# A change to a kernel

A Trainium2 kernel in raw Bass. Each change is traced through the code before it is run; then its result is given, and at the end why.

## The inputs

From the reference program:

~~~python
kernel_name = 'mk_gps_d1_gnn_r32_e59c22'
~~~

The reference program's inputs, by name, type and shape:

~~~text
x: float32 [50000, 256]
src: int32 [50000]
dst: int32 [50000]
edge_attr_64: float32 [50000, 64]
L0_gnn_W_edge: float32 [64, 64]
L0_gnn_W_n2m: float32 [128, 256]
L0_gnn_Wq: float32 [128, 128]
L0_gnn_bq: float32 [128]
L0_gnn_Wk: float32 [128, 128]
L0_gnn_bk: float32 [128]
L0_gnn_Wv: float32 [128, 128]
L0_gnn_bv: float32 [128]
L0_gnn_We: float32 [128, 64]
L0_gnn_Wskip: float32 [128, 128]
L0_gnn_bskip: float32 [128]
L0_gnn_Wbeta: float32 [1, 384]
L0_gnn_W_m2n: float32 [256, 128]
L0_mix_wq: float32 [256, 256]
L0_mix_bq: float32 [256]
L0_mix_wk: float32 [256, 256]
L0_mix_bk: float32 [256]
L0_mix_wv: float32 [256, 256]
L0_mix_bv: float32 [256]
L0_mix_wo: float32 [256, 256]
L0_mix_bo: float32 [256]
L0_ffn_weight: float32 [256, 256]
L0_ffn_bias: float32 [256]
~~~

## The kernel

This version passes the check below. Parts that the changes do not touch are left out, as marked.

~~~python
from contextlib import ExitStack
import concourse.bass as bass
from concourse import mybir
F32 = mybir.dt.float32
F32R = mybir.dt.float32r
BF16 = mybir.dt.bfloat16
I32 = mybir.dt.int32
ALU = mybir.AluOpType
ACT = mybir.ActivationFunctionType
AX_X = mybir.AxisListType.X
P = 128
N, D = 50000, 256
E, R = 50000, 64
C, H = 128, 4
# ... lines 15 to 18 left out
T = 4
U = T * P
NU = -(-N // U)
LAST = N - U
# ... lines 23 to 32 left out
    def __init__(self, i, k, total, cycle=2, apart=None):
        self.i, self.k, self.total, self.cycle, self.apart = i, k, total, cycle, apart
        self.j = cycle * i + k
        self.s = k % 2
        self.static = isinstance(i, int)
    def slot(self, n):
        return self.k % n
    def back(self, n):
        k = (self.k - n) % self.cycle
        return Step(self.i + (self.k - n - k) // self.cycle, k, self.total, self.cycle, self.apart)
    def ahead(self, n):
        return self.back(-n)
    def wait_count(self, eng, semaphore, value):
        wait = eng.wait_ge(semaphore, value)
        if self.apart is not None:
            wait.then_inc(self.apart, 1)
    def valid(self):
        return not self.static or 0 <= self.j < self.total
    def last(self):
        return self.static and self.j == self.total - 1
    def wait(self, eng, semaphore, per_step=1):
        self.wait_count(eng, semaphore, (self.j + 1) * per_step)
    def wait_free(self, eng, semaphore, per_step=1, slots=2):
        if not self.static or self.j >= slots:
            self.wait_count(eng, semaphore, (self.j - slots + 1) * per_step)
    def wait_dma(self, eng, slot_semaphores, dmas=1):
        n = len(slot_semaphores)
        uses = self.i * (self.cycle // n) + self.k // n + 1
        self.wait_count(eng, slot_semaphores[self.slot(n)], uses * (16 * dmas))
    def wait_dma_free(self, eng, slot_semaphores, dmas=1):
        n = len(slot_semaphores)
        if not self.static or self.j >= n:
            uses = self.i * (self.cycle // n) + self.k // n
            self.wait_count(eng, slot_semaphores[self.slot(n)], uses * (16 * dmas))
def sweep(eng, total, lead, lag, body, cycle=2, apart=None, reach=1):
    head = -(-lead // cycle) * cycle
    end = (total - 1 - reach) // cycle * cycle
    for j in range(head):
        body(Step(j // cycle, j % cycle, total, cycle, apart))
    with eng.Fori(head // cycle, end // cycle) as i:
        for k in range(cycle):
            body(Step(i, k, total, cycle, apart))
    for j in range(end, total + lag):
        body(Step(j // cycle, j % cycle, total, cycle, apart))
# ... lines 77 to 89 left out
        first = LAST if u == NU - 1 else u * U
# ... lines 91 to 94 left out
class Split:
    def __init__(self, t, name, shape):
        self.high, self.low = t.sb(name + "_high", shape, F32R), t.sb(name + "_low", shape, F32R)
    def fill(self, nc, dve, frm, semaphore, done):
        nc.vector.tensor_copy(self.high[:], frm).then_inc(semaphore, 1)
        dve.wait_ge(semaphore, done + 1)
        nc.vector.tensor_tensor(self.low[:], frm, self.high[:], ALU.subtract).then_inc(semaphore, 1)
def split_matmul(nc, out, lhs, rhs, cols, row, start, stop):
    nc.tensor.matmul(out, lhs.low[cols], rhs.high[row], start=start, stop=False)
    nc.tensor.matmul(out, lhs.high[cols], rhs.low[row], start=False, stop=False)
    return nc.tensor.matmul(out, lhs.high[cols], rhs.high[row], start=False, stop=stop)
class Tools:
# ... lines 107 to 109 left out
    def sb(self, name, shape, dt=F32):
        return self.ctx.enter_context(self.nc.sbuf_tensor(name, shape, dt))
    def psum(self, name, shape, dt=F32):
        return self.ctx.enter_context(self.nc.psum_tensor(name, shape, dt))
    def sem(self, name):
        semaphore = self.ctx.enter_context(self.nc.semaphore(name))
# ... lines 116 to 126 left out
    def sems(self, *names):
        return [self.sem(n) for n in names]
    def slots(self, name, n=2):
# ... lines 130 to 136 left out
def setup(nc, A, K):
    with ExitStack() as ctx:
# ... lines 139 to 166 left out
        psB = t.psum("setup_psB", [P, 512])
# ... lines 168 to 170 left out
        psF = t.psum("setup_psF", [P, 512])
        psG = t.psum("setup_psG", [P, 512])
        psH = t.psum("setup_psH", [P, 512])
        weights_in, index_in, edges_filled, const_set, const_done = t.sems(
            "weights_in", "index_in", "edges_filled", "const_set", "const_done")
# ... lines 176 to 183 stand in the diff
            (wedge_nat[:], A["L0_gnn_W_edge"]),
            (m2n_nat[:], A["L0_gnn_W_m2n"].rearrange("(c p) m -> p c m", c=DC)),
# ... lines 186 to 210 left out
        with nc.Block() as block:
# ... lines 212 to 267 left out
            def _(dve):
# ... lines 269 to 303 left out
                for r in range(1, 3):
                    to = b_sum[:, 1] if r == 1 else K.b_parts[:]
                    dve.wait_ge(parts, 6 + r)
                    nc.vector.scalar_tensor_tensor(out=to, in0=b_part[:, r], scalar=K.ident[0:3, r:r + 1],
                                                   in1=b_sum[:, r - 1], op0=ALU.mult, op1=ALU.add).then_inc(parts, 1)
                K.mixq.fill(nc, dve, mixq[:], split, 0)
                K.mixk.fill(nc, dve, mixk[:], split, 2)
# ... lines 311 to 316 stand in the diff
            def _(pe):
                pe.wait_ge(const_done, 1)
                pe.wait_ge(rows_ready, 1)
                for f, ps in ((src_f[:], psE), (dst_f[:, 1:U + 1], psF), (row_f[:], psG)):
# ... lines 321 to 342 left out
            def _(act):
# ... lines 344 to 351 stand in the diff
def row_of(v):
    return v.rearrange("(a n) -> a n", a=1)
def project(nc, A, K):
    with ExitStack() as ctx:
        t = Tools(nc, ctx)
        xt = [t.sb(f"pj_x{s}", [P, T, D]) for s in range(4)]
        xn = [t.sb(f"pj_xn{s}", [P, T, D]) for s in range(2)]
        bn = [t.sb(f"pj_bn{s}", [P, T, 6]) for s in range(2)]
        mv = [t.sb(f"pj_mv{s}", [P, T, 2]) for s in range(2)]
        ve = [t.sb(f"pj_ve{s}", [P, T]) for s in range(2)]
        mr = [t.sb(f"pj_mr{s}", [P, T, 2]) for s in range(2)]
# ... lines 363 to 365 left out
        pos = [t.sb(f"pj_pos{s}", [P, 2 * T], I32) for s in range(4)]
        psT = [t.psum(f"pj_psT{c}", [P, U]) for c in range(DC)]
        psM = [t.psum(f"pj_psM{s}", [P, U]) for s in range(2)]
        psP = [t.psum(f"pj_psP{n}", [P, 4 * C]) for n in range(T)]
        x_in, tabs_out = t.slots("pj_x_in", 4), t.slots("pj_tabs_out")
        pos_out, pos_done = K.project_pos_out, t.sem("pj_pos_done")
# ... lines 372 to 383 left out
                def body(st):
                    if st.static and st.j == 0:
                        load(st)
                        load(st.ahead(1))
                    if st.ahead(2).valid():
                        load(st.ahead(2))
                    done = st.back(5)
                    if done.valid():
                        done.wait(sp, p_added, T)
                        if done.last():
                            done.back(1).wait_dma(sp, tabs_out, 3)
                        for tab, lo, hi in ((K.kv_tab, 0, 2 * C), (K.q_tab, 2 * C, 3 * C), (K.skip_tab, 3 * C, 4 * C)):
                            sp.dma_start(tiles(tab, done), pr[done.s][:, :, lo:hi]).then_inc(tabs_out[done.s], 16)
# ... lines 397 to 524 left out
        xn = [t.sb(f"at_xn{s}", [P, T, D + 1]) for s in range(6)]
        mr = [t.sb(f"at_mr{s}", [P, T, 2]) for s in range(2)]
        xnT = [Split(t, f"at_xnT{s}", [P, DC, U]) for s in range(2)]
        z1 = [t.sb(f"at_z1{s}", [P, T, D]) for s in range(2)]
        ex = [t.sb(f"at_ex{s}", [P, T, D]) for s in range(2)]
        phi = [t.sb(f"at_phi{s}", [P, T, D]) for s in range(2)]
# ... lines 531 to 606 left out
                def body(st):
                    if st.valid():
                        gather(st)
# ... lines 610 to 892 left out
        psG = t.psum("ro_psG", [P, DC, D])
# ... lines 894 to 948 left out
def aggregate(nc, A, K):
    with ExitStack() as ctx:
        t = Tools(nc, ctx)
        vj = [t.sb(f"ag_vj{s}", [P, T, C]) for s in range(4)]
# ... lines 953 to 959 stand in the diff
        psW = [t.psum(f"ag_psW{s}", [P, U]) for s in range(2)]
        psG = [t.psum(f"ag_psG{s}", [P, U]) for s in range(2)]
        psR = [t.psum(f"ag_psR{s}", [P, T, C]) for s in range(2)]
        vj_in, wg_in, rows_out = t.slots("ag_vj_in", 4), t.slots("ag_wg_in", 4), t.slots("ag_rows_out", 4)
        v_turned, v_copied, w_spread, msg_done, run_done, run_turned, rows_done, pos_done = t.sems(
            "ag_v_turned", "ag_v_copied", "ag_w_spread", "ag_msg_done", "ag_run_done", "ag_run_turned",
            "ag_rows_done", "ag_pos_done")
        pos_out = K.aggregate_pos_out
        with nc.Block() as block:
            @block.sync
            def _(sp):
                def load(st):
# ... lines 972 to 974 left out
                    st.wait_free(sp, w_spread, slots=4)
# ... lines 976 to 978 left out
                def body(st):
                    if st.static and st.j == 0:
                        load(st)
# ... lines 982 to 995 stand in the diff
            def _(pe):
                def body(st):
                    if st.valid():
                        st.wait_dma(pe, vj_in)
                        st.wait_free(pe, v_copied)
# ... lines 1001 to 1019 stand in the diff
                    if st.valid():
# ... lines 1021 to 1038 stand in the diff
                        nc.vector.tensor_tensor(msg[st.s][:], vT[st.s][:], psW[st.s][:], ALU.mult).then_inc(msg_done, 1)
# ... lines 1040 to 1053 stand in the diff
            def _(pool):
                def body(st):
                    st.wait(pool, pos_done)
                    if st.last():
                        st.back(1).wait_dma(pool, pos_out, T // 2)
                    scatter_positions(nc, K, pos[st.slot(4)], range(T // 2, T), pos_out[st.slot(4)])
                sweep(pool, NU, 2, 0, body, cycle=4, apart=K.pool_waits)
# ... lines 1061 to 1063 left out
def combine(nc, A, K):
    HT = 2
    with ExitStack() as ctx:
        t = Tools(nc, ctx)
        def two(name, shape, dt=F32):
            return [t.sb(f"cb_{name}{s}", shape, dt) for s in range(2)]
        def two_split(name, shape):
            return [Split(t, f"cb_{name}{s}", shape) for s in range(2)]
        xt = [t.sb(f"cb_x{s}", [P, HT, D]) for s in range(8)]
        ax = [t.sb(f"cb_ax{s}", [P, HT, 2, C]) for s in range(8)]
        mr, xn = two("mr", [P, HT * 2]), two("xn", [P, HT, D])
        xnT, qnT, xmT = [two_split(n, [P, DC, HT * P]) for n in ("xnT", "qnT", "xmT")]
        qnF = two("qnF", [P, DC, HT * P])
# ... lines 1077 to 1085 stand in the diff
        psN = t.psum("cb_psN", [P, DC, HT * P])
        psO = t.psum("cb_psO", [P, HT * P])
        psF = t.psum("cb_psF", [P, HT, D])
        psM = t.psum("cb_psM", [P, DC, HT * P])
        psY = t.psum("cb_psY", [P, HT, D])
# ... lines 1091 to 1097 stand in the diff
            @block.sync
            def _(sp):
                def load(st):
                    slot = st.slot(8)
                    st.wait_free(sp, S["x1"], slots=8)
# ... lines 1103 to 1111 left out
                def body(st):
                    if st.static and st.j == 0:
                        load(st)
                        load(st.ahead(1))
                    if st.ahead(2).valid():
                        load(st.ahead(2))
                    done = st.back(8)
                    if done.valid():
                        done.wait(sp, S["y"])
                        if done.static and half_unit(done) == NU - 1:
                            done.back(1).wait_dma(sp, y_out)
                            done.back(2).wait_dma(sp, y_out)
                        sp.dma_start(half_rows(K.out, done), y[done.s][:]).then_inc(y_out[done.s], 16)
                sweep(sp, 2 * NU, 16, 8, body, cycle=8, apart=K.sp_waits)
                for s in range(2):
# ... lines 1127 to 1135 stand in the diff
                        col = st.s * HT + n
                        nc.gpsimd.indirect_dma_start(
                            out=ax[st.slot(8)][:, n, 0, :], out_offset=None, in_=K.run_tab[:, :],
                            in_offset=bass.IndirectOffsetOnAxis(ap=last_edge[st.slot(8) // 2][:, col:col + 1], axis=0),
                            ).then_inc(agg_in[st.slot(8)], 16)
# ... lines 1141 to 1165 stand in the diff
                        dif_of.wait_dma(pool, agg_in, HT)
                        dif_of.wait_free(pool, S["o"])
# ... lines 1168 to 1180 stand in the diff
            @block.vector
# ... lines 1182 to 1202 stand in the diff
                        d.wait_free(dve, S["xm"], HT, slots=4)
                        nc.vector.tensor_tensor(x1[d.slot(4)][:], xt[d.slot(8)][:], psF[:], ALU.add).then_inc(S["x1"], 1)
                    if e.valid():
                        e.wait(dve, S["Y"])
                        e.wait_dma_free(dve, y_out)
                        nc.vector.tensor_tensor(y[e.s][:], x1[e.slot(4)][:], psY[:], ALU.add).then_inc(S["y"], 1)
# ... lines 1209 to 1217 left out
                    if d.valid():
                        d.wait(dve, S["x1"])
                        for n in range(HT):
                            nc.vector.bn_stats(bn[d.s][:, n, :], x1[d.slot(4)][:, n, :]).then_inc(S["bn"], 1)
                    if a.valid():
                        a.wait(dve, S["phi"])
                        nc.vector.tensor_tensor(pk[a.s][:], psQ[a.s][:], rowwise(K.ksum[:], [P, HT, D]), ALU.mult
# ... lines 1225 to 1258 stand in the diff
                        nc.vector.tensor_tensor(qn[a.s][:].rearrange("p t (h d) -> p t h d", h=MH),
                                                psQ[a.s][:].rearrange("p t (h d) -> p t h d", h=MH),
                                                rn[a.s][:].rearrange("p t (h a) -> p t h a", a=1)
                                                .to_broadcast([P, HT, MH, MC]), ALU.mult).then_inc(S["qn"], 1)
                sweep(dve, 2 * NU, 8, 8, body, cycle=8)
            @block.tensor
            def _(pe):
                def turn(ps, tile, st):
                    for c in range(DC):
                        for n in range(HT):
                            mm = nc.tensor.transpose(ps[:, c, n * P:(n + 1) * P], tile[:, n, c * P:(c + 1) * P],
                                                     K.ident[:])
                    return mm
                def bias(to, row):
                    nc.tensor.matmul(to, K.ones3[:], K.b_parts[:, row, :], start=True, stop=False)
                def not_first(st):
                    return not (st.static and st.j == 0)
                def body(st):
                    q, b, f, m, e = st.back(1), st.back(3), st.back(4), st.back(6), st.back(7)
                    if st.valid():
                        st.wait(pe, S["xn"], HT)
# ... lines 1280 to 1290 stand in the diff
                        for n in range(HT):
                            bias(psQ[q.s][:, n, :], 0)
                            for c in range(DC):
                                mm = split_matmul(nc, psQ[q.s][:, n, :], xnT[q.s], K.mixq,
# ... lines 1295 to 1300 stand in the diff
                            pe.wait_ge(S["Nh"], b.j)
# ... lines 1302 to 1314 stand in the diff
                            bias(psF[:, n, :], 1)
                            for c in range(DC):
# ... lines 1317 to 1324 stand in the diff
                        if not_first(e):
                            pe.wait_ge(S["y"], e.j)
                        for n in range(HT):
                            bias(psY[:, n, :], 2)
                            for c in range(DC):
                                mm = split_matmul(nc, psY[:, n, :], xmT[e.s], K.ffnT,
                                                  (slice(None), c, slice(n * P, (n + 1) * P)), (slice(None), c),
                                                  start=False, stop=(c == DC - 1))
                        mm.then_inc(S["Y"], 1)
                sweep(pe, 2 * NU, 8, 7, body, cycle=8)
# ... lines 1335 to 1340 stand in the diff
                    for n in range(HT):
                        nc.scalar.activation(xn[st.s][:, n, :], xt[st.slot(8)][:, n, :], ACT.Identity,
                                             scale=mr[st.s][:, 2 * n:2 * n + 1], bias=mr[st.s][:, 2 * n + 1:2 * n + 2]
                                             ).then_inc(S["xn"], 1)
                def body(st):
                    a, b, d, m = st.back(1), st.back(3), st.back(5), st.back(6)
                    if st.static and st.j == 0:
                        normalise(st)
                    if st.valid():
                        st.wait(act, S["T"])
# ... lines 1351 to 1361 stand in the diff
                        nc.scalar.activation(ex[a.s][:], psQ[a.s][:], ACT.Exp, bias=K.minus_one[:]).then_inc(S["ex"], 1)
# ... lines 1363 to 1368 stand in the diff
                        b.wait_free(act, S["Nl"])
# ... lines 1370 to 1376 stand in the diff
                        d.wait(act, S["rs"])
                        d.wait(act, S["sh"])
                        d.wait_free(act, S["M"])
                        for n in range(HT):
# ... lines 1381 to 1386 stand in the diff
        t = Tools(nc, ctx)
        self.out = out
        self.pool_waits, self.dve_waits, self.pe_waits, self.sp_waits = t.sems(
            "pool_waits", "dve_waits", "pe_waits", "sp_waits")
        self.project_pos_out, self.aggregate_pos_out = t.slots("pj_pos_out", 4), t.slots("ag_pos_out", 4)
        self.kv_in, self.qd_in, self.agg_in = t.slots("at_kv_in", 6), t.slots("at_qd_in", 6), t.slots("cb_agg_in", 8)
# ... lines 1393 to 1399 left out
        self.ident = t.sb("ident", [P, P])
# ... lines 1401 to 1408 left out
        self.mixq, self.mixk = Split(t, "mixq", [P, DC, D]), Split(t, "mixk", [P, DC, D])
        self.b_kvqs = t.sb("b_kvqs", [P, 4 * C])
        self.b_k1, self.b_v = [t.sb(n, [P, D]) for n in ("b_k1", "b_v")]
        self.b_parts = t.sb("b_parts", [3, 3, D], BF16)
# ... lines 1413 to 1419 stand in the diff
        self.src_cols, self.dst_cols = [t.sb(n, [P, NU, T], I32) for n in ("src_cols", "dst_cols")]
        self.pos_cols = t.sb("pos_cols", [P, NU, 2 * T], I32)
        self.same = t.sb("same", [NU, U + 1])
        self.pen = t.sb("pen", [NU, U + 1])
        self.stat = t.sb("stat", [P, NU, T * 2])
        self.M = t.sb("M", [P, DC, D + 1])
# ... lines 1426 to 1431 left out
    def stat_half(self, st):
        half = slice(st.s * T, (st.s + 1) * T)
        if st.static:
            return self.stat[:, half_unit(st), half]
        return self.stat[:, bass.ds(half_unit(st), 1), half].rearrange("p a b -> p (a b)")
    def cols_at(self, cols, j):
        if isinstance(j, int):
            return cols[:, j, :]
        return cols[:, bass.ds(j, 1), :].rearrange("p a b -> p (a b)")
# ... lines 1441 to 1443 left out
        K = Kept(nc, ctx, out)
# ... lines 1445 to 1461 left out
~~~

## The check

Each version is built for the chip and then run in the instruction-level simulator with its race detector on. The run must end, and the outputs must be finite and agree with the reference within bounds. A version can fail by a data race, a semaphore race, a deadlock, NaN or inf, wrong values, a read of memory that it has not written, or a refusal by the build. The simulator fills memory that was never written with NaN and refuses most reads of bytes that still belong to an earlier tile. The race detector takes semaphore waits and drains, with what follows from them, as order. Queue order serves between TensorE's matmuls and transposes, except in the row-tile case below; on another engine it does not order a compute instruction's write after an earlier compute instruction's read, whatever the distance. It also counts as data races, when nothing orders them, two engines on one PSUM bank and 32-partition quadrant, reads included; two matmuls from different row tiles of one tiling mode into one bank and quadrant; and two Pool instructions in which different Q7 cores both read or both write the same 16 partitions, the cores being counted from each operand's start partition. A wait on an engine's compute instruction covers its earlier compute instructions. Most reads of SBUF or PSUM bytes last written under another tensor's name are refused, padding included.

## Change 1, to the kernel above

~~~diff
--- before.py
+++ after.py
@@ -176,8 +176,8 @@
         weights_turned, weT_ready, edgeT_ready, cols_turned, rows_turned = t.sems(
             "weights_turned", "weT_ready", "edgeT_ready", "cols_turned", "rows_turned")
         vec, dst_ready, rows_ready, parts = t.sems("setup_vec", "dst_ready", "rows_ready", "bias_parts")
-        sel_set, split, fills_set, edge_set, fills_out = t.sems(
-            "sel_set", "weights_split", "fills_set", "edge_set", "fills_out")
+        sel_set, split, fills_set, edge_set, fills_out, n2m_copied = t.sems(
+            "sel_set", "weights_split", "fills_set", "edge_set", "fills_out", "n2m_copied")
         loads = [
             (n2m_nat[:], A["L0_gnn_W_n2m"]),
             (we_nat[:], A["L0_gnn_We"]),
@@ -311,6 +311,8 @@
                 dve.wait_ge(weights_turned, 4)
                 K.kvqsT.fill(nc, dve, psA[:], split, 4)
                 K.ffnT.fill(nc, dve, psC[:].rearrange("p (c o) -> p c o", c=DC), split, 6)
+                dve.wait_ge(n2m_copied, 1)
+                K.m2nT.fill(nc, dve, psB[:, D:2 * D], split, 8)
                 nc.vector.tensor_tensor(K.gate_w[:, 0, :], wbeta[:, 0, :], wbeta[:, 2, :], ALU.add)
                 nc.vector.tensor_tensor(K.gate_w[:, 1, :], wbeta[:, 1, :], wbeta[:, 2, :], ALU.subtract)
             @block.tensor
@@ -344,8 +346,7 @@
                 act.wait_ge(weights_turned, 1)
                 nc.scalar.copy(weT[:], psD[0:R, 0:C]).then_inc(weT_ready, 1)
                 act.wait_ge(weights_turned, 4)
-                nc.scalar.copy(K.n2mT[:].rearrange("p c m -> p (c m)"), psB[:, 0:D])
-                nc.scalar.copy(K.m2nT[:], psB[:, D:2 * D])
+                nc.scalar.copy(K.n2mT[:].rearrange("p c m -> p (c m)"), psB[:, 0:D]).then_inc(n2m_copied, 1)
                 act.wait_ge(edgeT_ready, 1)
                 nc.scalar.copy(K.edgeT[:], psH[0:R, 0:C])
         t.clear()
@@ -953,7 +954,7 @@
         wg = [t.sb(f"ag_wg{s}", [WR, U], BF16) for s in range(4)]
         vT = [t.sb(f"ag_vT{s}", [P, U]) for s in range(2)]
         msg = [t.sb(f"ag_msg{s}", [P, U]) for s in range(2)]
-        run = [t.sb(f"ag_run{s}", [P, U]) for s in range(2)]
+        run = [t.sb(f"ag_run{s}", [P, U]) for s in range(4)]
         rows = [t.sb(f"ag_rows{s}", [P, T, C]) for s in range(4)]
         pos = [t.sb(f"ag_pos{s}", [P, 2 * T], I32) for s in range(4)]
         psV = [t.psum(f"ag_psV{s}", [P, U]) for s in range(2)]
@@ -982,14 +983,14 @@
                         load(st.ahead(1))
                     if st.ahead(2).valid():
                         load(st.ahead(2))
-                    done = st.back(3)
+                    done = st.back(4)
                     if done.valid():
                         done.wait(sp, rows_done)
                         if done.last():
                             done.back(1).wait_dma(sp, rows_out)
                         sp.dma_start(unit_rows(K.run_tab, done).rearrange("(t p) d -> p t d", p=P),
                                      rows[done.slot(4)][:]).then_inc(rows_out[done.slot(4)], 16)
-                sweep(sp, NU, 4, 3, body, cycle=4, reach=2)
+                sweep(sp, NU, 4, 4, body, cycle=4, reach=2)
                 for s in range(4):
                     sp.wait_ge(rows_out[s], 16 * len(range(s, NU, 4)))
             @block.tensor
@@ -1001,19 +1002,20 @@
                         for n in range(T):
                             mm = nc.tensor.transpose(psV[st.s][:, n * P:(n + 1) * P], vj[st.slot(4)][:, n, :], K.ident[:])
                         mm.then_inc(v_turned, 1)
+                    late = st.back(3)
+                    if late.valid():
+                        late.wait(pe, run_done)
+                        late.wait_free(pe, rows_done)
+                        for n in range(T):
+                            mm = nc.tensor.transpose(psR[late.s][:, n, :], run[late.slot(4)][:, n * P:(n + 1) * P], K.ident[:])
+                        mm.then_inc(run_turned, 1)
+                    if st.valid():
                         st.wait_dma(pe, wg_in)
                         st.wait_free(pe, run_done)
                         nc.tensor.matmul(psW[st.s][:], K.sel_w[:], wg[st.slot(4)][:], start=True, stop=True)
                         nc.tensor.matmul(psG[st.s][:], K.sel_m[:], wg[st.slot(4)][:], start=True, stop=True
                                          ).then_inc(w_spread, 1)
-                    late = st.back(2)
-                    if late.valid():
-                        late.wait(pe, run_done)
-                        late.wait_free(pe, rows_done)
-                        for n in range(T):
-                            mm = nc.tensor.transpose(psR[late.s][:, n, :], run[late.s][:, n * P:(n + 1) * P], K.ident[:])
-                        mm.then_inc(run_turned, 1)
-                sweep(pe, NU, 4, 2, body, cycle=4)
+                sweep(pe, NU, 4, 3, body, cycle=4)
             @block.scalar
             def _(act):
                 def body(st):
@@ -1021,18 +1023,24 @@
                         st.wait(act, v_turned)
                         st.wait_free(act, msg_done)
                         nc.scalar.copy(vT[st.s][:], psV[st.s][:]).then_inc(v_copied, 1)
-                    late = st.back(2)
+                    late = st.back(3)
                     if late.valid():
                         late.wait(act, run_turned)
                         late.wait_dma_free(act, rows_out)
                         nc.scalar.copy(rows[late.slot(4)][:], psR[late.s][:]).then_inc(rows_done, 1)
-                sweep(act, NU, 4, 2, body, cycle=4)
+                sweep(act, NU, 4, 3, body, cycle=4)
             @block.vector
             def _(dve):
-                def body(st):
-                    if st.valid():
-                        st.wait_dma_free(dve, pos_out, T // 2)
-                        nc.vector.tensor_copy(pos[st.slot(4)][:], K.cols_at(K.pos_cols, st.j)).then_inc(pos_done, 1)
+                def position(st):
+                    st.wait_dma_free(dve, pos_out, T // 2)
+                    nc.vector.tensor_copy(pos[st.slot(4)][:], K.cols_at(K.pos_cols, st.j)).then_inc(pos_done, 1)
+                def body(st):
+                    if st.static and st.j == 0:
+                        position(st)
+                        position(st.ahead(1))
+                    if st.ahead(2).valid():
+                        position(st.ahead(2))
+                    if st.valid():
                         st.wait(dve, v_copied)
                         st.wait(dve, w_spread)
                         st.wait_free(dve, run_done)
@@ -1040,14 +1048,14 @@
                     mid = st.back(1)
                     if mid.valid():
                         mid.wait(dve, msg_done)
-                        mid.wait_free(dve, run_turned)
+                        mid.wait_free(dve, run_turned, slots=4)
                         if mid.static and mid.j == 0:
                             first = 0.0
                         else:
                             dve.wait_ge(run_done, mid.j)
                             col = U - DUP if mid.last() else U
-                            first = run[1 - mid.s][:, col - 1:col]
-                        nc.vector.tensor_tensor_scan(run[mid.s][:], psG[mid.s][:], msg[mid.s][:], first,
+                            first = run[mid.back(1).slot(4)][:, col - 1:col]
+                        nc.vector.tensor_tensor_scan(run[mid.slot(4)][:], psG[mid.s][:], msg[mid.s][:], first,
                                                      ALU.mult, ALU.add).then_inc(run_done, 1)
                 sweep(dve, NU, 4, 1, body, cycle=4)
             @block.gpsimd
@@ -1077,9 +1085,11 @@
         ex, pk, qn = two("ex", [P, HT, D]), two("pk", [P, HT, D]), two("qn", [P, HT, D])
         nrm, rn = two("nrm", [P, HT, MH]), two("rn", [P, HT, MH])
         gp, gs, ge, beta = two("gp", [P, HT, 2 * C]), two("gs", [P, HT]), two("ge", [P, HT]), two("beta", [P, HT])
-        dif, o, oT = two("dif", [P, HT, C]), two("o", [P, HT, C]), two("oT", [P, HT * P])
+        dif, o = two("dif", [P, HT, C]), two("o", [P, HT, C])
+        oT, oF = two_split("oT", [P, HT * P]), two("oF", [P, HT * P])
         x1 = [t.sb(f"cb_x1{s}", [P, HT, D]) for s in range(4)]
         bn, mv, ve, sh = two("bn", [P, HT, 6]), two("mv", [P, HT, 2]), two("ve", [P, HT]), two("sh", [P, HT])
+        nm = two("nm", [P, HT])
         rs, xm, y = two("rs", [P, HT]), two("xm", [P, HT, D]), two("y", [P, HT, D])
         psT = t.psum("cb_psT", [P, DC, HT * P])
         psQ = [t.psum(f"cb_psQ{s}", [P, HT, D]) for s in range(2)]
@@ -1091,7 +1101,7 @@
         last_edge = [t.sb(f"cb_last_edge{s}", [P, T], I32) for s in range(4)]
         x_in, skip_in, agg_in = t.slots("cb_x_in", 8), t.slots("cb_skip_in", 8), K.agg_in
         edge_in, y_out = t.slots("cb_edge_in", 4), t.slots("cb_y_out")
-        names = ("mr xn T Th Tl q ex phi pk nrm nre rn qn N Nc Nh Nl gs ge gb beta dif db o O Oc F x1 bn mv ve rs sh "
+        names = ("mr xn T Th Tl q ex phi pk nrm nre rn qn N Nc Nh Nl gs ge gb beta dif db o O Oc Oh Ol F x1 bn mv ve nm rs sh "
                  "xm M Mh Ml Y y").split()
         S = {n: t.sem("cb_" + n) for n in names}
         with nc.Block() as block:
@@ -1127,9 +1137,6 @@
                     sp.wait_ge(y_out[s], 16 * NU)
             @block.gpsimd
             def _(pool):
-                def stat(st):
-                    st.wait_free(pool, S["xn"], HT)
-                    nc.gpsimd.tensor_copy(mr[st.s][:], K.stat_half(st)).then_inc(S["mr"], 1)
                 def gather(st):
                     unit_of(st).wait_dma(pool, edge_in)
                     for n in range(HT):
@@ -1141,25 +1148,29 @@
                 def body(st):
                     a, b, d = st.back(2), st.back(3), st.back(5)
                     if st.static and st.j == 0:
-                        stat(st)
                         gather(st)
                     if st.ahead(1).valid():
-                        stat(st.ahead(1))
                         st.ahead(1).wait_free(pool, S["gs"], HT, slots=8)
                         gather(st.ahead(1))
                     if d.valid():
                         d.wait(pool, S["mv"], HT)
                         nc.gpsimd.tensor_scalar(ve[d.s][:], mv[d.s][:, :, 1], EPS, None, ALU.add).then_inc(S["ve"], 1)
+                        nc.gpsimd.tensor_scalar(nm[d.s][:], mv[d.s][:, :, 0], -1.0, None, ALU.mult).then_inc(S["nm"], 1)
                         d.wait(pool, S["ve"])
                         d.wait_free(pool, S["xm"], HT)
-                        d.wait_free(pool, S["sh"])
                         nc.gpsimd.tensor_tensor(rs[d.s][:], ve[d.s][:], K.neg_half[:, 0:HT], ALU.pow
                                                 ).then_inc(S["rs"], 1)
+                        d.wait(pool, S["nm"])
+                        d.wait(pool, S["rs"])
+                        nc.gpsimd.tensor_tensor(sh[d.s][:], nm[d.s][:], rs[d.s][:], ALU.mult).then_inc(S["sh"], 1)
                     if b.valid():
                         b.wait(pool, S["Nh"])
                         b.wait_free(pool, S["F"])
                         nc.gpsimd.tensor_tensor(qnT[b.s].low[:], qnF[b.s][:], qnT[b.s].high[:], ALU.subtract
                                                 ).then_inc(S["Nl"], 1)
+                        b.wait(pool, S["Oh"])
+                        nc.gpsimd.tensor_tensor(oT[b.s].low[:], oF[b.s][:], oT[b.s].high[:], ALU.subtract
+                                                ).then_inc(S["Ol"], 1)
                     dif_of = st.back(1)
                     if dif_of.valid():
                         dif_of.wait_dma(pool, skip_in)
@@ -1168,13 +1179,8 @@
                         nc.gpsimd.tensor_tensor(dif[dif_of.s][:], ax[dif_of.slot(8)][:, :, 1, :],
                                                 ax[dif_of.slot(8)][:, :, 0, :], ALU.subtract).then_inc(S["dif"], 1)
                     if a.valid():
-                        a.wait(pool, S["beta"])
-                        a.wait(pool, S["dif"])
+                        a.wait(pool, S["db"], HT)
                         a.wait_free(pool, S["O"])
-                        nc.gpsimd.tensor_tensor(dif[a.s][:], dif[a.s][:],
-                                                beta[a.s][:].rearrange("p (t c) -> p t c", c=1)
-                                                .to_broadcast([P, HT, C]), ALU.mult).then_inc(S["db"], 1)
-                        a.wait(pool, S["db"])
                         nc.gpsimd.tensor_tensor(o[a.s][:], dif[a.s][:], ax[a.slot(8)][:, :, 0, :], ALU.add
                                                 ).then_inc(S["o"], 1)
                 sweep(pool, 2 * NU, 8, 5, body, cycle=8, apart=K.pool_waits)
@@ -1182,21 +1188,20 @@
             def _(dve):
                 def rowwise(tile, shape):
                     return tile.rearrange("p (a d) -> p a d", a=1).to_broadcast(shape)
-                def body(st):
-                    g = st.back(1)
+                def gate(st, n):
+                    if n == 0:
+                        st.wait_dma(dve, skip_in)
+                        st.wait_dma(dve, agg_in, HT)
+                        st.wait_free(dve, S["ge"])
+                    nc.vector.tensor_tensor_reduce(
+                        out=gp[st.s][:, n, :], in0=ax[st.slot(8)][:, n, :, :].rearrange("p a c -> p (a c)"),
+                        in1=K.gate_w[:].rearrange("p a c -> p (a c)"), scale=1.0, scalar=0.0,
+                        op0=ALU.mult, op1=ALU.add, accum_out=gs[st.s][:, n:n + 1]).then_inc(S["gs"], 1)
+                def body(st):
                     a = st.back(2)
                     d = st.back(5)
                     m = st.back(6)
                     e = st.back(8)
-                    if g.valid():
-                        g.wait_dma(dve, skip_in)
-                        g.wait_dma(dve, agg_in, HT)
-                        g.wait_free(dve, S["ge"])
-                        for n in range(HT):
-                            nc.vector.tensor_tensor_reduce(
-                                out=gp[g.s][:, n, :], in0=ax[g.slot(8)][:, n, :, :].rearrange("p a c -> p (a c)"),
-                                in1=K.gate_w[:].rearrange("p a c -> p (a c)"), scale=1.0, scalar=0.0,
-                                op0=ALU.mult, op1=ALU.add, accum_out=gs[g.s][:, n:n + 1]).then_inc(S["gs"], 1)
                     if d.valid():
                         d.wait(dve, S["F"])
                         d.wait_free(dve, S["y"], slots=4)
@@ -1225,34 +1230,34 @@
                                                 ).then_inc(S["pk"], 1)
                     if d.valid():
                         d.wait_free(dve, S["ve"])
-                        d.wait_free(dve, S["sh"])
+                        d.wait_free(dve, S["nm"])
                         dve.wait_ge(S["bn"], (d.j + 1) * HT).then_inc(K.dve_waits, 1)
                         for n in range(HT):
                             nc.vector.bn_aggr(mv[d.s][:, n, :], bn[d.s][:, n, :]).then_inc(S["mv"], 1)
-                    if m.valid():
-                        m.wait(dve, S["Mh"])
-                        m.wait_free(dve, S["Y"])
-                        nc.vector.tensor_tensor(xmT[m.s].low[:], psM[:], xmT[m.s].high[:], ALU.subtract
-                                                ).then_inc(S["Ml"], 1)
                     if a.valid():
                         a.wait(dve, S["pk"])
                         nc.vector.tensor_reduce(nrm[a.s][:], pk[a.s][:].rearrange("p t (h d) -> p t h d", h=MH),
                                                 AX_X, ALU.add).then_inc(S["nrm"], 1)
                         a.wait(dve, S["ge"])
                         nc.vector.tensor_scalar(ge[a.s][:], ge[a.s][:], 1.0, None, ALU.add).then_inc(S["gb"], 1)
+                    if st.valid():
+                        gate(st, 0)
+                    if a.valid():
                         a.wait(dve, S["nrm"])
                         nc.vector.tensor_scalar(nrm[a.s][:], nrm[a.s][:], 1e-6, None, ALU.add).then_inc(S["nre"], 1)
                         a.wait(dve, S["gb"])
-                        a.wait_free(dve, S["o"])
+                        a.wait_free(dve, S["db"], HT)
                         nc.vector.reciprocal(beta[a.s][:], ge[a.s][:]).then_inc(S["beta"], 1)
+                    if st.valid():
+                        gate(st, 1)
+                    if a.valid():
                         a.wait(dve, S["nre"])
                         nc.vector.reciprocal(rn[a.s][:], nrm[a.s][:]).then_inc(S["rn"], 1)
-                    if d.valid():
-                        d.wait(dve, S["rs"])
-                        d.wait_free(dve, S["xm"], HT)
-                        nc.vector.scalar_tensor_tensor(out=sh[d.s][:], in0=mv[d.s][:, :, 0], scalar=-1.0,
-                                                       in1=rs[d.s][:], op0=ALU.mult, op1=ALU.mult
-                                                       ).then_inc(S["sh"], 1)
+                    if m.valid():
+                        m.wait(dve, S["Mh"])
+                        m.wait_free(dve, S["Y"])
+                        nc.vector.tensor_tensor(xmT[m.s].low[:], psM[:], xmT[m.s].high[:], ALU.subtract
+                                                ).then_inc(S["Ml"], 1)
                     if a.valid():
                         a.wait(dve, S["rn"])
                         a.wait_free(dve, S["N"])
@@ -1280,11 +1285,6 @@
                         if not_first(st):
                             pe.wait_ge(S["Tl"], st.j)
                         turn(psT, xn[st.s], st).then_inc(S["T"], 1)
-                    if m.valid():
-                        m.wait(pe, S["xm"], HT)
-                        if not_first(m):
-                            pe.wait_ge(S["Ml"], m.j)
-                        turn(psM, xm[m.s], m).then_inc(S["M"], 1)
                     if q.valid():
                         q.wait(pe, S["Tl"])
                         q.wait_free(pe, S["qn"])
@@ -1295,6 +1295,11 @@
                                                   (slice(None), c, slice(n * P, (n + 1) * P)), (slice(None), c),
                                                   start=False, stop=(c == DC - 1))
                         mm.then_inc(S["q"], 1)
+                    if m.valid():
+                        m.wait(pe, S["xm"], HT)
+                        if not_first(m):
+                            pe.wait_ge(S["Ml"], m.j)
+                        turn(psM, xm[m.s], m).then_inc(S["M"], 1)
                     if b.valid():
                         b.wait(pe, S["qn"])
                         if not_first(b):
@@ -1302,13 +1307,13 @@
                         turn(psN, qn[b.s], b).then_inc(S["N"], 1)
                         b.wait(pe, S["o"])
                         if not_first(b):
-                            pe.wait_ge(S["Oc"], b.j)
+                            pe.wait_ge(S["Oh"], b.j)
                         for n in range(HT):
                             mm = nc.tensor.transpose(psO[:, n * P:(n + 1) * P], o[b.s][:, n, :], K.ident[:])
                         mm.then_inc(S["O"], 1)
                     if f.valid():
                         f.wait(pe, S["Nl"])
-                        f.wait(pe, S["Oc"])
+                        f.wait(pe, S["Ol"])
                         if not_first(f):
                             pe.wait_ge(S["x1"], f.j)
                         for n in range(HT):
@@ -1317,8 +1322,9 @@
                                 split_matmul(nc, psF[:, n, :], qnT[f.s], K.G,
                                              (slice(None), c, slice(n * P, (n + 1) * P)), (slice(None), c),
                                              start=False, stop=False)
-                            mm = nc.tensor.matmul(psF[:, n, :], oT[f.s][:, n * P:(n + 1) * P], K.m2nT[:],
-                                                  start=False, stop=True)
+                            mm = split_matmul(nc, psF[:, n, :], oT[f.s], K.m2nT,
+                                              (slice(None), slice(n * P, (n + 1) * P)), slice(None),
+                                              start=False, stop=True)
                         mm.then_inc(S["F"], 1)
                     if e.valid():
                         e.wait(pe, S["Ml"])
@@ -1335,6 +1341,8 @@
             @block.scalar
             def _(act):
                 def normalise(st):
+                    st.wait_free(act, S["xn"], HT)
+                    nc.scalar.copy(mr[st.s][:], K.stat_half(st)).then_inc(S["mr"], 1)
                     st.wait_dma(act, x_in)
                     st.wait(act, S["mr"])
                     st.wait_free(act, S["T"])
@@ -1351,11 +1359,6 @@
                         st.wait_free(act, S["q"])
                         st.wait_free(act, S["Tl"])
                         nc.scalar.copy(xnT[st.s].high[:], psT[:]).then_inc(S["Th"], 1)
-                    if m.valid():
-                        m.wait(act, S["M"])
-                        m.wait_free(act, S["Y"])
-                        m.wait_free(act, S["Ml"])
-                        nc.scalar.copy(xmT[m.s].high[:], psM[:]).then_inc(S["Mh"], 1)
                     if a.valid():
                         a.wait(act, S["q"])
                         a.wait_free(act, S["phi"])
@@ -1363,6 +1366,11 @@
                         a.wait(act, S["gs"], HT)
                         a.wait_free(act, S["beta"])
                         nc.scalar.activation(ge[a.s][:], gs[a.s][:], ACT.Exp, scale=-1.0).then_inc(S["ge"], 1)
+                    if m.valid():
+                        m.wait(act, S["M"])
+                        m.wait_free(act, S["Y"])
+                        m.wait_free(act, S["Ml"])
+                        nc.scalar.copy(xmT[m.s].high[:], psM[:]).then_inc(S["Mh"], 1)
                     if b.valid():
                         b.wait(act, S["N"])
                         b.wait_free(act, S["F"])
@@ -1370,7 +1378,9 @@
                         nc.scalar.copy(qnF[b.s][:], psN[:]).then_inc(S["Nc"], 1)
                         nc.scalar.copy(qnT[b.s].high[:], psN[:]).then_inc(S["Nh"], 1)
                         b.wait(act, S["O"])
-                        nc.scalar.copy(oT[b.s][:], psO[:]).then_inc(S["Oc"], 1)
+                        b.wait_free(act, S["Ol"])
+                        nc.scalar.copy(oF[b.s][:], psO[:]).then_inc(S["Oc"], 1)
+                        nc.scalar.copy(oT[b.s].high[:], psO[:]).then_inc(S["Oh"], 1)
                     if st.ahead(1).valid():
                         normalise(st.ahead(1))
                     if d.valid():
@@ -1381,6 +1391,13 @@
                             nc.scalar.activation(xm[d.s][:, n, :], x1[d.slot(4)][:, n, :], ACT.Identity,
                                                  scale=rs[d.s][:, n:n + 1], bias=sh[d.s][:, n:n + 1]
                                                  ).then_inc(S["xm"], 1)
+                    c = st.back(2)
+                    if c.valid():
+                        c.wait(act, S["beta"])
+                        c.wait(act, S["dif"])
+                        for n in range(HT):
+                            nc.scalar.activation(dif[c.s][:, n, :], dif[c.s][:, n, :], ACT.Copy,
+                                                 scale=beta[c.s][:, n:n + 1]).then_inc(S["db"], 1)
                 sweep(act, 2 * NU, 8, 6, body, cycle=8)
 class Kept:
     def __init__(self, nc, ctx, out):
@@ -1413,7 +1430,7 @@
         self.ones3 = t.sb("ones3", [3, P], BF16)
         self.kvqsT = Split(t, "kvqsT", [P, 4 * C])
         self.n2mT = t.sb("n2mT", [P, DC, C])
-        self.m2nT = t.sb("m2nT", [P, D])
+        self.m2nT = Split(t, "m2nT", [P, D])
         self.ffnT = Split(t, "ffnT", [P, DC, D])
         self.edgeT = t.sb("edgeT", [R, C])
         self.gate_w = t.sb("gate_w", [P, 2, C])
~~~

### Trace

**Step 1: the hunks in order.**
- Setup: a new semaphore `n2m_copied`. DVE fills `K.m2nT` from `psB[:, D:2 * D]` at `split` 8, and ACT keeps only the `n2mT` copy.
- Aggregate: `run` goes from 2 to 4 slots. The turn of `run` and the copy to `rows` move from back(2) to back(3), the store from back(3) to back(4). On PE the turn stands before psW/psG, and `pos` is filled two steps ahead.
- Combine buffers: `oT` becomes a Split, `oF` and `nm` are new, and so are semaphores `nm Oh Ol`.
- Combine Pool: it loses `mr` and the beta product, and gains `nm`, `sh` and `oT.low`.
- Combine DVE: the gate moves from back(1) to st and is cut in two. `sh` leaves and `xmT.low` moves later.
- Combine PE and ACT: M comes after q, psF takes a split product, and ACT does `mr`, `oF`, `oT.high` and `dif*beta`, with `db` now HT per step.
- Kept: `m2nT` becomes a Split.

**Step 2: setup.** Do ACT and DVE meet on psB? ACT reads `psB[:, 0:D]` and increments `n2m_copied`; DVE does `dve.wait_ge(n2m_copied, 1)` first, so no bank collision. The fills take `split` 0-2, 2-4, 4-6, 6-8, and now 8-10; `done + 1` = 9 is met only by the new copy. Shapes are [P,256] on both sides. Later users of psB among left-out lines cannot be seen.

**Step 3: aggregate, sweeps.** N = 50000 and U = 512 give NU = 98. DVE, PE and ACT: head 4, end = 96//4*4 = 96. PE and ACT end at step 100, whose back(3) is 97. SP has reach 2: end 92, tail to 101, back(4) = 97. In SP's head, back(4) is -4..-1, static and invalid; step 4 gives 0. No unit is skipped or doubled. `position(st.ahead(2))` at looped step 95 gives 97, the last; tail steps 96 and 97 give invalid units.

**Step 4: `run` slots.** Scan 10 writes slot 2, last holding scan 6. `wait_free(dve, run_turned, slots=4)` asks for 7, so turn 6 is done. Scan 7 also read slot 2 as its carry, and DVE order alone would not cover that; `dve.wait_ge(run_done, mid.j)` asks for 10, so scan 9 and everything before it is done. The carry slot is `mid.back(1).slot(4)` = 1, scan 9's.

**Step 5: aggregate, waits in a ring?** PE step 20 turns V(20), then wants run_done 18 (scan 17, DVE step 18) and rows_done 16 (copy 15, ACT step 18). W(20) wants run_done 19 (scan 18, DVE step 19), which needs w_spread 20 from PE step 19. Scan 18 asks run_turned 15, turn 14, PE step 17. Everything points to earlier steps. SP's load 22 at step 20 asks w_spread 19, W(18), so `wg` is free. SP's store 16 needs ACT's copy 16 at ACT step 19. No cycle.

**Step 6: `rows`, psR and `pos`.** ACT copies rows 17 after rows_out of unit 13. psR[17 % 2] waits for copy 15. `position(22)` writes slot 2 after pos_out[2] reaches 5*32, scatter 18 complete; Pool's scatter 18 needs pos_done 19, given at DVE step 16. Scatter 22 cannot increment before that wait, so the semaphore count is clean.

**Step 7: gate at st.** Gate(t) waits agg_in for gather t, issued at the start of Pool body t-1, and skip_in, loaded in SP body t-2. `gs[t.s]` was read by ge(t-2); `st.wait_free(dve, S["ge"])` asks t-1, which ACT gives in body t-1 after gs(t-2), written by DVE in body t-2. The second half needs no wait, since the agg_in count covers both gathers. gather(t+8) waits for gs(t). `gp` written twice is ordered through ge.

**Step 8: combine, a deadlock?** Waits within the same body t:
- PE wants only x1(t-5) and y(t-8), DVE's first two printed operations there, which need F(t-5) and Y(t-8) of PE body t-1.
- ACT wants T, q, M, N, O from PE, rs and sh from Pool, beta from DVE. PE reaches T, q, M, N and O without anything of body t.
- Pool wants mv from DVE before rs and sh, then Nh, Oh, and last db from ACT. Its rs and sh precede its waits on ACT.
- DVE wants Mh from ACT, before ACT's waits on Pool and on O; nothing printed wants Pool body t.

There is no cycle in the printed lines. Lines 1209 to 1217, with phi and Tl, are left out.

**Step 9: `nm`, `rs`, `sh` on Pool.** Is `nm(d)` written over a read by sh(d-2)? The write precedes `wait_free(xm)`. But at d-1 Pool waited for its own ve(d-1), nm(d-1) and rs(d-1), issued after sh(d-2), and a wait on an engine's compute instruction covers its earlier compute instructions. This also holds at tail step 200. sh and rs are rewritten after `d.wait_free(pool, S["xm"], HT)`. mv is rewritten after ve and nm of d-2. The value, -mean times rs, is unchanged. All operands start at partition 0, so each Q7 core keeps its partitions.

**Step 10: `oF`, `oT`.** PE O(b) waits `Oh` >= b.j; Oh follows the oF copy on ACT, so psO has been read twice. ACT's writes wait F(b-2) and Ol(b-2); Pool's low waits F(b-2) and Oh(b). F waits Ol, which carries Oh, hence high. Indexing gives lhs [128,128] and rhs [128,256]; bias opens the group, and only the last product has stop=True. Pool touches no PSUM here: it reads the SBUF copy `oF`, as the Trainium skill's PSUM page requires.

**Step 11: `dif`, `beta`, `db`.** dif(j) waits o(j-2), which waited db(j-2). ACT waits beta and dif, scales each half in place and increments twice; both readers use HT. beta is rewritten after `wait_free(dve, S["db"], HT)`. A [P,1] scale pointer is an operand that the Trainium skill's ScalarE page allows; the bias stays immediate.

**Step 12: `mr` on ACT.** The copy waits xn of j-2, then `st.wait(act, S["mr"])` before use. `stat_half` is [P,4], `mr` [P,4], and ahead(1) carries into i+1 at k = 7. Its producer is an earlier phase.

**Step 13: moved blocks and space.** xmT.low keeps Mh and Y; psM is rewritten after Ml. Removing DVE's rs wait leaves bn and x1 still guarded by later bn, y and xm waits. Growth is about 4 KiB in aggregate, 4 KiB in combine and 1 KiB kept; the full total cannot be formed.

**Step 14: weighing.** No fault stands. The riskiest new access is the `nm` rewrite, closed by Pool's own `d.wait(pool, S["ve"])` one step earlier; next is the 4-slot `run` carry, closed by `dve.wait_ge(run_done, mid.j)`. The remaining doubt is left-out users of `m2nT` and space. The forecast is a pass.

Verdict before the run: it passes the check (chance of passing: 84 in 100).

### Result

The version passed the check.

## Why change 1 passed

A near version failed with a data race:

~~~text
PsumBankConflict: PSUM bank conflict (core 0): DVE READ(setup_psB) and the earlier Activation READ(setup_psB) both use PSUM bank 1, partitions 0-31, and nothing orders them: the earlier instruction is Activation instruction #2 and engine DVE is only synchronized with Activation instructions through #0.
Prior Instruction I-222 : ACT TensorCopy wait:S[weights_turned]>=4 out=[dt.float32@n2mT_set:[[256, 128], [1, 256]]] in=[dt.float32@setup_psB_set:[[512, 128], [1, 256]]] 
Current Instruction I-180 : DVE TensorCopy out=[dt.float32r@m2nT_high_set:[[256, 128], [1, 256]]] in=[dt.float32@setup_psB_set+256:[[512, 128], [1, 256]]]  update:S[weights_split]++1
~~~

From that version to this one (the hunks that bear on the fault; 14 others are left out):

~~~diff
--- before.py
+++ after.py
@@ -177,6 +177,6 @@
             "weights_turned", "weT_ready", "edgeT_ready", "cols_turned", "rows_turned")
         vec, dst_ready, rows_ready, parts = t.sems("setup_vec", "dst_ready", "rows_ready", "bias_parts")
-        sel_set, split, fills_set, edge_set, fills_out = t.sems(
-            "sel_set", "weights_split", "fills_set", "edge_set", "fills_out")
+        sel_set, split, fills_set, edge_set, fills_out, n2m_copied = t.sems(
+            "sel_set", "weights_split", "fills_set", "edge_set", "fills_out", "n2m_copied")
         loads = [
             (n2m_nat[:], A["L0_gnn_W_n2m"]),
@@ -312,4 +312,5 @@
                 K.kvqsT.fill(nc, dve, psA[:], split, 4)
                 K.ffnT.fill(nc, dve, psC[:].rearrange("p (c o) -> p c o", c=DC), split, 6)
+                dve.wait_ge(n2m_copied, 1)
                 K.m2nT.fill(nc, dve, psB[:, D:2 * D], split, 8)
                 nc.vector.tensor_tensor(K.gate_w[:, 0, :], wbeta[:, 0, :], wbeta[:, 2, :], ALU.add)
@@ -346,5 +347,5 @@
                 nc.scalar.copy(weT[:], psD[0:R, 0:C]).then_inc(weT_ready, 1)
                 act.wait_ge(weights_turned, 4)
-                nc.scalar.copy(K.n2mT[:].rearrange("p c m -> p (c m)"), psB[:, 0:D])
+                nc.scalar.copy(K.n2mT[:].rearrange("p c m -> p (c m)"), psB[:, 0:D]).then_inc(n2m_copied, 1)
                 act.wait_ge(edgeT_ready, 1)
                 nc.scalar.copy(K.edgeT[:], psH[0:R, 0:C])
~~~

The place most easily broken is the new DVE read of `psB[:, D:2 * D]` in setup. `psB` is [P, 512] in float32, 2 KiB per partition, so it fills one bank. ACT reads columns 0 to 255 of it for `n2mT`; the new `K.m2nT.fill` reads columns 256 to 511 on DVE. Without the new wait both engines have only `weights_turned` 4 ahead of these reads, which comes after the writes and does not order one reader against the other.

The near version lacks the semaphore, the wait and the increment. Its message names the pair: ACT I-222 and DVE I-180, both reading `setup_psB`, bank 1, partitions 0-31, with DVE synchronized with ACT only through #0 while the copy is #2. Here `.then_inc(n2m_copied, 1)` sits on the copy itself and `dve.wait_ge(n2m_copied, 1)` stands before the fill, so the reads cannot overlap.

The deciding rule is in the message and in the Trainium skill's PSUM page: two engines on one bank and quadrant collide, read against read and disjoint columns included. In the kernel before the change ACT made both copies out of `psB`, so one engine read both halves.

The 14 other hunks between the two versions are not printed; the near version's run stopped at `psB` and shows nothing about what they change.

The trace in hindsight. Step 2 decided it: it asked whether ACT and DVE meet on `psB` and closed that with `dve.wait_ge(n2m_copied, 1)`, the very line whose absence failed the near version. The recounted numbers hold: `end` 96 and 92, tails to 100 and 101, scan 10 asking `run_turned` 7, scatter slot 2 reaching 5*32, growth near 4, 4 and 1 KiB. Step 14 ranked the `nm` rewrite riskiest and left `psB` unnamed, though the near fault lay there. Steps 2, 8 and 13 left open unseen users of `psB`, the lines hiding `phi` and `Tl`, and the space total; the pass settles these for the simulator and build, not for the chip.

To carry over. When a PSUM evacuation moves from one engine to another, check every other engine that reads or writes the same bank and quadrant, even at disjoint columns and even read against read, and find the semaphore wait between them.
